# A change to a kernel

A Trainium2 kernel in raw Bass. Each change is traced through the code before it is run; then its result is given, and at the end why.

## The inputs

From the reference program:

~~~python
kernel_name = 'mk_macaron_d1_jaxref_r4_8cde1e'
~~~

The reference program's inputs, by name, type and shape:

~~~text
L0_attn_x: float32 [2, 2048, 256]
L0_attn_in_proj_w: float32 [1024, 256]
L0_attn_conv_w: float32 [512, 4]
L0_attn_conv_b: float32 [512]
L0_attn_x_proj_w: float32 [96, 512]
L0_attn_dt_proj_w: float32 [512, 64]
L0_attn_dt_proj_b: float32 [512]
L0_attn_A_log: float32 [512, 16]
L0_attn_D: float32 [512]
L0_attn_out_proj_w: float32 [256, 512]
L0_attn_c_fc_w: float32 [512, 256]
L0_attn_c_proj_w: float32 [256, 512]
L0_ffn_gate_w: float32 [8, 256]
L0_ffn_gate_b: float32 [8]
L0_ffn_W1: float32 [8, 256, 1024]
L0_ffn_b1: float32 [8, 1024]
L0_ffn_W2: float32 [8, 1024, 256]
L0_ffn_b2: float32 [8, 256]
~~~

## The kernel

This version passes the check below. Parts that the changes do not touch are left out, as marked.

~~~python
import math
import concourse.bass as bass
from concourse import mybir
from contextlib import ExitStack
FP32 = mybir.dt.float32
FP32R = mybir.dt.float32r
BF16 = mybir.dt.bfloat16
U32 = mybir.dt.uint32
ALU = mybir.AluOpType
ACT = mybir.ActivationFunctionType
AX = mybir.AxisListType
P = 128
TOKENS, D = 4096, 256
BATCH = 2
TT = TOKENS // P
DK = D // P
EXPERTS, FF, TOPK = 8, 1024, 2
CAP = 640
ROWS_E = TOPK * CAP
BLOCKS = EXPERTS * ROWS_E // P
CH = 256
CPE = ROWS_E // CH
CHT = CH // P
# ... lines 24 to 27 left out
LN_EPS = 1e-5
RMS_EPS = 1.1920928955078125e-07
DI, DS, DC, DR = 512, 16, 4, 64
EK = DI // P
CT = 512
CTT = CT // P
MCH = TOKENS // CT
# ... lines 35 to 37 left out
W_OUT = W_DT + DI
W_FC = W_OUT + EK * D
W_PJ = W_FC + DK * 2 * D
W_ALL = W_PJ + EK * D
C_CW, C_CB, C_DB, C_D, C_AL, C_ALL = 0, 4, 5, 6, 7, 7 + DS
def sem_maker(nc, C, tag):
    def get(name, own=False):
        full = f"{tag}_{name}" if own else f"{tag[0]}_{name}"
        if full not in C["sems"]:
            C["sems"][full] = C["whole"].enter_context(nc.semaphore(full))
# ... lines 48 to 51 left out
def chain(eng, sem, before=0):
    count = [0]
    def link(instruction):
        count[0] += 1
# ... lines 56 to 61 stand in the diff
        sem, sb = sem_maker(nc, C, tag), buf_maker(nc, ctx, tag)
        st = sb("stats", [P, TT, 6])
        small = sb("small", [P, 6, TT])
        mean, rstd, dif, mhalf = small[:, 0, :], small[:, 1, :], small[:, 2, :], small[:, 3, :]
        NX = 4
        xn = sb("xn", [P, NX, 4, D])
        xnT = sb("xnT", [P, 2, DK, 4 * P])
        lg = sb("lg", [P, TT, EXPERTS])
        pr = sb("pr", [P, TT, EXPERTS])
# ... lines 71 to 77 stand in the diff
        inc = sb("inc", [P, TOPK, TT, EXPERTS])
        zcol = sb("zcol", [P, TT])
        base = sb("base", [P, TOPK, EXPERTS])
        kept = sb("kept", [P, TOPK, EXPERTS])
        slot = sb("slot", [P, TOPK, TT])
        count_i = sb("count_i", [P, P], mybir.dt.int32)
        number_i = sb("number_i", [P, TOPK, TT], mybir.dt.int32)
# ... lines 85 to 90 left out
        low_u = sb("low_u", [P, TOPK, TT], U32)
        low = sb("low", [P, TOPK, TT])
        high = sb("high", [P, TOPK, TT])
        masks = sb("masks", [P, 2, TOPK * TT], mybir.dt.int32)
        GT, NH = 4, 4
        inlow = sb("inlow", [P, NH, GT, TOPK, P], BF16)
        hot = sb("hot", [P, NH, TOPK, GT, BLOCKS])
# ... lines 98 to 104 stand in the diff
        dch, var_ok, rstd_ok = sem("dch"), sem("var_ok"), sem("rstd_ok")
        xn_ok, tp_ok, xnT_ok, lgp_ok, lg_ok = sem("xn_ok"), sem("tp_ok"), sem("xnT_ok"), sem("lgp_ok"), sem("lg_ok")
        sh_ok, ex_ok, ohb_ok, cum_ok = sem("sh_ok"), sem("ex_ok"), sem("ohb_ok"), sem("cum_ok")
        xn_out, xn_free = [sem(f"xn_out{g}") for g in range(NX)], sem("xn_free")
        counted, place_ok, block_ok = sem("counted"), sem("place_ok"), sem("block_ok")
        apart_ok, abs_ok = sem("apart_ok"), sem("abs_ok")
        hot_ok, hot_used, tab_ok = sem("hot_ok"), sem("hot_used"), sem("tab_ok")
        XN0, HU0 = NX, NH
        TP0, LG0 = NX, 2
        block = ctx.enter_context(nc.Block())
        QUARTERS, HALVES = 4, 2
        Q = TT // QUARTERS
        @block.sync
        def _(sp):
            if x_dram is not None:
                for q in range(4):
                    sp.dma_start(X[:, q * Q:(q + 1) * Q, :],
                                 x_dram[q * Q * P:(q + 1) * Q * P, :].rearrange("(t p) d -> p t d", p=P)).then_inc(x_in[q], 16)
            def store(h):
                for g in range(NX):
# ... lines 125 to 142 stand in the diff
                sp.dma_start(sums[q * Q * P:(q + 1) * Q * P, :].rearrange("(t p) d -> p t d", p=P),
                             X[:, q * Q:(q + 1) * Q, :]).then_inc(based, 16)
            sp.wait_ge(w_ok, 1)
            sp.dma_start(xrows[:, D:D + TOPK].rearrange("(t p) c -> p t c", p=P), halves[:, :, :]).then_inc(w_out, 16)
            sp.wait_ge(based, 16 * QUARTERS)
            sp.wait_ge(w_out, 16)
        @block.vector
        def _(dve):
            V = nc.vector
            link = chain(dve, dch)
            V.memset(zrow[:, :], 0.0).then_inc(zero_set, 1)
            V.memset(mhalf, -0.5)
            V.memset(zcol[:, :], 1.0)
# ... lines 156 to 163 stand in the diff
                                       mean[:, bass.ds(t, 1)], rstd[:, bass.ds(t, 1)], ALU.subtract, ALU.mult)
            def statistics(q):
                dve.wait_ge(x_ready, q + 1)
                for a in range(Q):
                    t = bass.ds(q * Q + a, 1)
                    last = V.bn_stats(st[:, t, :].rearrange("p o s -> p (o s)"), X[:, t, :].rearrange("p o d -> p (o d)"))
                LINKS = 6
                slink = chain(dve, stat_ok, q * LINKS)
                slink(last)
                qs = bass.ds(q * Q, Q)
                m, rs, df, s = mean[:, qs], rstd[:, qs], dif[:, qs], st[:, qs, :]
                V.tensor_tensor(m, s[:, :, 1], s[:, :, 4], ALU.add)
                V.tensor_tensor(df, s[:, :, 1], s[:, :, 4], ALU.subtract)
                slink(V.tensor_tensor(rs, s[:, :, 2], s[:, :, 5], ALU.add))
                slink(V.tensor_scalar(m, m, 0.5, None, ALU.mult))
                slink(V.tensor_tensor(df, df, df, ALU.mult))
                slink(V.tensor_scalar(df, df, 0.25, LN_EPS, ALU.mult, ALU.add))
                slink(V.scalar_tensor_tensor(rs, rs, 1.0 / D, df, ALU.mult, ALU.add))
                dve.sem_inc(var_ok, 1)
            def norm(h, quarter):
                dve.wait_ge(rstd_ok, h * 2 + (quarter + 1))
                for g in (2 * quarter, 2 * quarter + 1):
                    dve.wait_ge(xn_free, h * NX + (g + 1))
                    dve.wait_ge(tp_ok, h * NX + (g + 1))
# ... lines 188 to 217 stand in the diff
            f = lambda a: a[:, :, :, :].rearrange("p c t e -> p (c t e)")
            link(V.tensor_copy(f(tot), PS[:, 1, :]))
            for c in range(TOPK):
                for e in range(EXPERTS):
                    last = V.tensor_tensor_scan(inc[:, c, :, e], zcol[:, :], tot[:, c, :, e], 0.0, ALU.mult, ALU.add)
            link(last)
            link(V.tensor_tensor(f(pos), PS[:, 0, :], f(inc), ALU.add))
# ... lines 225 to 244 left out
            dve.sem_inc(place_ok, 1)
            dve.wait_ge(counted, 2)
# ... lines 247 to 268 left out
            both = masks[:, 1, 0:1].bitcast(U32).to_broadcast([P, BLOCKS])
            V.tensor_tensor(R["token"][:, :], R["dest"][:, :], both, ALU.bitwise_and)
        @block.gpsimd
        def _(gp):
            G = nc.gpsimd
            G.iota(count_i[:, :], pattern=[[1, P]], base=0, channel_multiplier=0)
            G.iota(part_i[:, :], pattern=[[0, 1]], base=0, channel_multiplier=1)
            G.iota(number_i[:, :, :], pattern=[[TT, TOPK], [1, TT]], base=1, channel_multiplier=0).then_inc(counted, 1)
            gp.wait_ge(counted, 1)
            G.tensor_copy(count[:, :], count_i[:, :])
# ... lines 279 to 285 stand in the diff
            gp.wait_ge(place_ok, 1)
            for i in range(TT // (NH * GT)):
                for g in range(NH):
                    gp.wait_ge(hot_used, i * NH + (g + 1))
                    for c in range(TOPK):
                        t = bass.ds(i * (NH * GT) + g * GT, GT)
                        last = G.tensor_tensor(hot[:, g, c, :, :], count[:, 0:BLOCKS].unsqueeze(1).to_broadcast([P, GT, BLOCKS]),
                                               high[:, c, t].unsqueeze(2).to_broadcast([P, GT, BLOCKS]), ALU.subtract)
# ... lines 294 to 311 stand in the diff
                    one = hot[:, g, :, :, :].rearrange("p c a s -> p (c a) s")
                    nc.scalar.activation(one, one, ACT.Abs).then_inc(abs_ok, 1)
                    act.wait_ge(abs_ok, i * (2 * NH) + (2 * g + 1))
                    nc.scalar.activation(one, one, ACT.Relu, scale=-1.0, bias=1.0).then_inc(abs_ok, 1)
                    act.wait_ge(abs_ok, i * (2 * NH) + (2 * g + 2))
                    nc.scalar.activation(inblock[:, g, :, :, 1, :].rearrange("p c a s -> p (c a) s"), one, ACT.Copy,
                                         scale=part_no[:, :]).then_inc(block_ok, 1)
        @block.tensor
# ... lines 320 to 326 stand in the diff
                        for k in range(DK):
                            for a in range(4):
                                last = nc.tensor.transpose(PS[:, 2 * g + k, a * P:(a + 1) * P],
                                                           xn[:, pair + g, a, k * P:(k + 1) * P], C["ident"][:, :])
                        last.then_inc(tp_ok, 1)
                    for g in range(2):
                        pe.wait_ge(xnT_ok, h * NX + (pair + g + 1))
                        pe.wait_ge(lg_ok, h * NX + (pair + g + 1))
# ... lines 335 to 339 left out
                        last.then_inc(lgp_ok, 1)
# ... lines 341 to 343 left out
            nc.tensor.matmul(PS[:, 1, :], C["onesb"][:, :], ohf, start=True, stop=True).then_inc(cum_ok, 1)
            pe.sem_inc(hot_used, HU0)
            pe.wait_ge(zero_set, 1)
            both = PS[:, 2, 0:2 * BLOCKS]
# ... lines 348 to 364 left out
def experts(nc, tag, C, PS, R, raw, xrows, sums, W1, W2, b2):
    ctx = ExitStack()
    with ctx:
        sem, sb = sem_maker(nc, C, tag), buf_maker(nc, ctx, tag)
# ... lines 369 to 398 left out
        def chunks(eng, step):
# ... lines 400 to 429 left out
        def _(gp):
# ... lines 431 to 437 left out
            def column(buffer, c, t):
                at = (c % CPE) * CHT + t
# ... lines 440 to 478 left out
        def _(pe):
            M = nc.tensor.matmul
            pe.sem_inc(y_ok, Y0)
            def turn(i, c, first=False):
# ... lines 483 to 517 left out
            def down_products(c, w):
                for t in range(CHT):
                    ts = slice(t * P, (t + 1) * P)
# ... lines 521 to 572 left out
        def _(dve):
# ... lines 574 to 609 left out
            def out(i, c):
# ... lines 611 to 614 left out
                V.tensor_tensor(ysb[:, c % CPE, :, :], PS[:, B_Y + c % 2, :].rearrange("p (t d) -> p t d", t=CHT),
                                b2.unsqueeze(1).to_broadcast([P, CHT, D]), ALU.add).then_inc(yb_ok, 1)
# ... lines 617 to 627 left out
            def step(i, c, last):
# ... lines 629 to 634 left out
                dve.wait_ge(y_ok, i * TURN + (c + Y0))
                if not (last and c + 1 >= TURN):
                    hidden(*((i, c + 1) if c + 1 < TURN else (i + 1, c + 1 - TURN)))
                out(i, c)
# ... lines 639 to 645 stand in the diff
        MW = sb("MW", [P, W_ALL])
        mc = sb("mc", [P, EK, C_ALL])
        A = sb("A", [P, EK, DS])
        skip = sb("skip", [P, EK, P])
        taps = sb("taps", [P, EK, DC, P])
        mask = sb("mask", [P, MCH + 1], U32)
        fmask = sb("fmask", [P, MCH + 1])
# ... lines 653 to 656 left out
        mhalf = sb("mhalf", [P, 2, 2 * CTT])
        eps = sb("eps", [P, CTT])
        XI = sb("XI", [P, EK, DC - 1 + CT])
        U = sb("U", [P, 2, EK, CT])
        TH = sb("TH", [P, 6, CT])
        T3 = TH[:, 0:EK, :]
        def hid(e, n=1):
            at = e + 4 if e < 2 else e
            return TH[:, at:at + n, :]
        xrT = sb("xrT", [P, DK, CT])
        hT = sb("hT", [P, DK, CT])
# ... lines 668 to 670 left out
        SZ = sb("SZ", [P, 2, CTT, DI])
        YT = sb("YT", [P, 2, CT])
        DT = sb("DT", [P, EK, CT])
        DTU = sb("DTU", [P, EK, CT])
# ... lines 675 to 683 left out
        w_in, mc_in, dch, a_raw, a_ok, diag_ok = (sem(n) for n in ("w_in", "mc_in", "dch", "a_raw", "a_ok", "diag_ok"))
        var_ok, pow_ok, stat_ok, w_in2 = (sem(n) for n in ("var_ok", "pow_ok", "stat_ok", "w_in2"))
        CALLS = [(0, 1), (1, 1)] + [(n, 2) for n in range(2, MCH, 2)]
        landed, stat_ch = [sem(f"landed{n}") for n in range(len(CALLS))], sem("stat_ch")
        f_w, f_r = sem("f_w"), sem("f_r")
        b_w, b_r = ([sem(f"{n}{b}") for b in range(2)] for n in ("b_w", "b_r"))
        xr_ok, tail_ok, u_ok, sz_ok, joined = sem("xr_ok"), sem("tail_ok"), sem("u_ok"), sem("sz_ok"), sem("joined")
        sp_exp, sp_ln, dt_ok, dtu_ok = (sem(n) for n in ("sp_exp", "sp_ln", "dt_ok", "dtu_ok"))
        bc_out = sem("bc_out")
        b_in, c_in = ([sem(f"{n}_in{b}") for b in range(NBC)] for n in "bc")
        dA_ok, dB_ok, scanned, g_ok, p_ok, g_read, kept, p_kept = (sem(n) for n in (
            "dA_ok", "dB_ok", "scanned", "g_ok", "p_ok", "g_read", "kept", "p_kept"))
# ... lines 696 to 701 stand in the diff
        STEPS = PAIRS * DS
        def on_pool(n, j):
            return j == 1 and n % 4 == 1
# ... lines 705 to 709 left out
        def wait_product(eng, k, n, j):
            signal, each, so_far = product(n % STEPS, j)
            eng.wait_ge(signal, k * each + (so_far if n >= 0 else so_far - each))
# ... lines 713 to 717 left out
        LATE = {
# ... lines 719 to 722 left out
        EARLY = {
# ... lines 724 to 739 left out
        def uses(turn, bank):
            late, early, back = turn not in ("end",), turn in ("first", "mid"), turn in ("mid", "last", "end")
            return [use for use in RING if BANK[use] == bank and (
                (late and use in LATE) or (early and use in EARLY) or (back and use in BACK))]
        def so_far(use, k):
            turn = k if use in LATE else k - 1 if use in EARLY else k + 1
# ... lines 746 to 764 left out
        def wait_written(eng, use, k):
            if in_first(use, k):
                eng.wait_ge(f_w, F_FIRST[use] + 1)
            else:
                b, n = so_far(use, k)
                eng.wait_ge(b_w[b], n + 1)
        def wait_read(eng, k, *wanted, into=None):
            if in_first(wanted[0], k):
                eng.wait_ge(f_r, max(F_FIRST[use] for use in wanted) + 1)
                return
            for b in range(2):
                of_bank = [use for use in wanted if BANK[use] == b]
                if of_bank and not (into and BANK[into] == b):
                    eng.wait_ge(b_r[b], so_far(max(of_bank, key=RING.index), k)[1] + 1)
        def written(use, k):
            return f_w if in_first(use, k) else b_w[BANK[use]]
# ... lines 781 to 787 stand in the diff
            for k in range(1, MCH - 1):
                turn(k, k % 2, True, True)
# ... lines 790 to 795 stand in the diff
                if LATE[p][engine] == n:
                    front(p, k, par)
            for p in EARLY:
                if EARLY[p][engine] == n and has_front:
                    front(p, k + 1, 1 - par)
# ... lines 801 to 808 left out
        def _(sp):
            def load_sums(call):
                n, chunks = CALLS[call]
                sp.dma_start(X[:, n * CTT:(n + chunks) * CTT, :],
                             sums[n * CT:(n + chunks) * CT, :].rearrange("(t p) d -> p t d", p=P)).then_inc(landed[call], 16)
            load_sums(0)
            sp.dma_start(mc[:, :, :], mamba_c).then_inc(mc_in, 16)
            sp.dma_start(MW[:, 0:W_XP], mamba_w[:, 0:W_XP]).then_inc(w_in, 16)
            load_sums(1)
            sp.dma_start(MW[:, W_XP:], mamba_w[:, W_XP:]).then_inc(w_in2, 16)
            for call in range(2, len(CALLS)):
                load_sums(call)
            def load(k, p, s):
                n = p * DS + s
                for j, landed in ((0, b_in), (1, c_in)):
                    if n >= NBC or not is_first(k):
                        if j == 0:
                            sp.wait_ge(dB_ok, k * STEPS + (n - NBC + 1))
                        else:
                            if on_pool((n - NBC) % STEPS, 1):
                                wait_product(sp, k, n - NBC, 1)
                                sp.sem_inc(c_free, 1)
                            wait_product(sp, k, n - NBC, 0 if on_pool((n - NBC) % STEPS, 1) else 1)
                    src = bc_dram[bass.ds(k, 1), j, s:s + 1, :].rearrange("o q t -> (o q) t")
                    sp.dma_start(BC[:, s % NBC, j, :], src.to_broadcast([P, CT])).then_inc(landed[s % NBC], 16)
# ... lines 834 to 837 left out
            def front(p, k, par):
                if p == ("xp", 0):
                    send(k)
            def turn(k, par, has_front, has_back):
                sp.wait_ge(bc_out, k * 16 + 16)
                for p in range(PAIRS):
                    for s in range(DS):
                        load(k, p, s)
# ... lines 846 to 851 stand in the diff
            pe.wait_ge(w_in, 16)
            def wait_free(use, k):
                if in_first(use, k):
# ... lines 855 to 867 left out
                    last = nc.tensor.transpose(bank(p, k)[:, a * P:(a + 1) * P], YT[:, e % 2, a * P:(a + 1) * P], C["ident"][:, :])
                return last
            def front(p, k, par):
# ... lines 871 to 877 left out
                        last = nc.tensor.transpose(bank(p, k)[:, t * P:(t + 1) * P], XR[:, t, n * P:(n + 1) * P], C["ident"][:, :])
# ... lines 879 to 904 left out
            def back(p, k, par):
# ... lines 906 to 911 left out
                elif kind in ("out", "pj"):
                    at, src = (W_OUT, lambda e: T3[:, e:e + 1, :]) if kind == "out" else (W_PJ, hid)
# ... lines 914 to 929 left out
                        last = nc.tensor.transpose(bank(p, k)[:, t * P:(t + 1) * P], XR[:, t, n * P:(n + 1) * P], C["ident"][:, :])
                elif kind == "fc":
                    wait_read(pe, k, ("hT", 0), ("hT", 1), into=p)
# ... lines 933 to 935 left out
            def turn(k, par, has_front, has_back):
                for p in range(PAIRS):
                    for s in range(DS):
                        n = p * DS + s
                        items(ON_PE, n, k, par, has_front, has_back, front, back)
                        if s == 0:
# ... lines 942 to 946 left out
                            for j in range(2):
                                for a in range(CTT):
                                    ts = slice(a * P, (a + 1) * P)
                                    M(PS[:, B_Y + j, ts], U[:, par, 2 * p + j, ts], skip[:, 2 * p + j, :], start=(a == 0), stop=False)
                        for j in range(2):
                            wait_product(pe, k, n, j)
                            for a in range(CTT):
                                ts = slice(a * P, (a + 1) * P)
# ... lines 955 to 961 stand in the diff
                return nc.scalar.activation(out, in_, func, **kw)
            def exp_set():
                act.preload_act_table_set("natural_log_exp_and_others")
            act.wait_ge(mc_in, 16)
            exp_set()
            F(A[:, :, :], mc[:, :, C_AL:C_AL + DS], ACT.Exp).then_inc(a_raw, 1)
# ... lines 968 to 971 left out
            def front(p, k, par):
# ... lines 973 to 980 left out
                elif kind == "T":
                    F(xrT[:, n, :], bank(p, k), ACT.Copy).then_inc(read(p, k), 1)
                    if n == 1 and not is_first(k):
                        F(XI[:, :, 0:DC - 1], XI[:, :, CT:], ACT.Copy, scale=fmask[:, bass.ds(k, 1)]).then_inc(tail_ok, 1)
                elif kind == "x":
                    act.wait_ge(tail_ok, k + 1)
                    F(XI[:, n, DC - 1:], bank(p, k), ACT.Copy).then_inc(read(p, k), 1)
# ... lines 988 to 1033 left out
            def back(p, k, par):
# ... lines 1035 to 1065 left out
            def decay(k, p, s):
# ... lines 1067 to 1071 left out
                for j in range(2):
# ... lines 1073 to 1079 left out
                    F(state(n, j), DT[:, e, :], ACT.Exp, scale=A[:, e, s:s + 1]).then_inc(dA_ok, 1)
            def keep(k, p, s):
                n = p * DS + s
                F(ST[:, s, 2 * p + 1:2 * p + 2], HS[:, CT - 1:CT], ACT.Copy, scale=fmask[:, bass.ds(k + 1, 1)]).then_inc(p_kept, 1)
            def turn(k, par, has_front, has_back):
# ... lines 1085 to 1087 left out
                for p in range(PAIRS):
                    for s in range(DS):
# ... lines 1090 to 1092 left out
                        elif has_front:
                            decay(k + 1, 0, n + AHEAD - STEPS)
                        if on_pool(n, 1):
                            keep(k, p, s)
                        items(ON_ACT, n, k, par, has_front, has_back, front, back)
# ... lines 1098 to 1103 stand in the diff
            gp.sem_inc(xa_ok, XA0)
            def factors(call, n, chunks):
                sl = bass.ds(n * CTT, chunks * CTT)
                gp.wait_ge(var_ok, call + 1)
                G_.tensor_tensor(tk[:, 1:3, sl], tk[:, 1:3, sl], mhalf[:, :, 0:chunks * CTT], ALU.pow).then_inc(pow_ok, 1)
                gp.wait_ge(pow_ok, call * 3 + 1)
                G_.tensor_tensor(rrms[:, sl], rrms[:, sl], rstd[:, sl], ALU.mult).then_inc(pow_ok, 1)
                G_.tensor_tensor(shift[:, sl], nmean[:, sl], rstd[:, sl], ALU.mult).then_inc(pow_ok, 1)
                gp.wait_ge(pow_ok, call * 3 + 3)
                G_.tensor_tensor(rshift[:, sl], nmean[:, sl], rrms[:, sl], ALU.mult).then_inc(stat_ok, chunks)
            for call, (n, chunks) in enumerate(CALLS):
                factors(call, n, chunks)
            def front(p, k, par):
                kind, n = p
                es = slice(2 * n, 2 * n + 2)
                if kind == "add":
                    gp.wait_ge(sp_ln, k * 2 + (n + 1))
                    G_.tensor_tensor(DT[:, es, :], DT[:, es, :], sp1[:, :, :], ALU.add).then_inc(dt_ok, 1)
                elif kind == "du":
                    gp.wait_ge(u_ok, k + 1)
                    gp.wait_ge(dt_ok, k * 2 + (n + 1))
                    G_.tensor_tensor(DTU[:, es, :], DT[:, es, :], U[:, par, es, :], ALU.mult).then_inc(dtu_ok, 1)
            def back(p, k, par):
                kind, n = p
                if kind == "v":
                    gp.wait_ge(sq_ok, k + 1)
                    G_.tensor_tensor(ssq[:, :], ssq[:, :], eps[:, :], ALU.add).then_inc(v_ok, 1)
                    gp.wait_ge(v_ok, k + 1)
                    G_.tensor_tensor(ssq[:, :], ssq[:, :], mhalf[:, 0, 0:CTT], ALU.pow).then_inc(rs_ok, 1)
                elif kind == "xa":
# ... lines 1134 to 1139 stand in the diff
                if not (is_first(k) and n < NG):
                    gp.wait_ge(g_read, k * STEPS + (n - NG + 1))
                G_.tensor_tensor(G[:, n % NG, 1, :], HS[:, :], BC[:, n % NBC, 1, :], ALU.mult).then_inc(p_ok, 1)
            def turn(k, par, has_front, has_back):
                for p in range(PAIRS):
                    es = slice(2 * p, 2 * p + 2)
                    gp.wait_ge(dtu_ok, k * 2 + (p + 1))
                    for s in range(DS):
                        n = p * DS + s
                        gp.wait_ge(b_in[s % NBC], k * (16 * STEPS // NBC) + 16 * (n // NBC + 1))
                        if not (is_first(k) and n < 2):
                            gp.wait_ge(scanned, k * (2 * STEPS) + (2 * n - 2))
                        G_.tensor_tensor(dB[:, s % 2, :, :], DTU[:, es, :], BC[:, s % NBC, 0:1, :].to_broadcast([P, 2, CT]),
                                         ALU.mult).then_inc(dB_ok, 1)
# ... lines 1154 to 1160 stand in the diff
            link = chain(dve, dch)
            V.memset(mhalf[:, :, :], -0.5)
            V.memset(eps[:, :], RMS_EPS)
            link(V.memset(fmask[:, :], 1.0))
            link(V.memset(mask[:, :].bitcast(mybir.dt.int32), -1))
            V.memset(ST[:, :, :], 0.0)
            V.memset(XI[:, :, 0:DC - 1], 0.0).then_inc(tail_ok, 1)
# ... lines 1168 to 1170 left out
            def tile(k, t, n=1):
                x = X[:, bass.ds(k * CTT + t, n), :]
                return x.rearrange("p o d -> p (o d)") if n == 1 else x
            LINKS = 10
            def statistics(call, n, chunks):
                slink = chain(dve, stat_ch, call * LINKS)
                dve.wait_ge(landed[call], 16)
                for t in range(chunks * CTT):
                    last = V.bn_stats(st[:, t, :], tile(n, t))
                slink(last)
                w = chunks * CTT
                mn, rs, rr = (a[:, bass.ds(n * CTT, w)] for a in (nmean, rstd, rrms))
                v, dif, s = var[:, 0, 0:w], var[:, 1, 0:w], st[:, 0:w, :]
                V.tensor_tensor(mn, s[:, :, 1], s[:, :, 4], ALU.add)
                V.tensor_tensor(dif, s[:, :, 1], s[:, :, 4], ALU.subtract)
                slink(V.tensor_tensor(v, s[:, :, 2], s[:, :, 5], ALU.add))
                slink(V.tensor_scalar(mn, mn, -0.5, None, ALU.mult))
                slink(V.tensor_tensor(dif, dif, dif, ALU.mult))
                slink(V.tensor_scalar(dif, dif, 0.25, None, ALU.mult))
                slink(V.scalar_tensor_tensor(v, v, 1.0 / D, dif, ALU.mult, ALU.add))
                slink(V.tensor_scalar(rs, v, LN_EPS, None, ALU.add))
                slink(V.reciprocal(rr, rs))
                slink(V.tensor_tensor(rr, rr, v, ALU.mult))
                slink(V.tensor_scalar(rr, rr, RMS_EPS, None, ALU.add))
                dve.sem_inc(var_ok, 1)
# ... lines 1196 to 1199 left out
                        V.tensor_scalar(taps[:, e, t, :], C["ident"][:, :], mc[:, e, C_CW + t:C_CW + t + 1], None, ALU.mult)
                    last = V.tensor_scalar(skip[:, e, :], C["ident"][:, :], mc[:, e, C_D:C_D + 1], None, ALU.mult)
# ... lines 1202 to 1208 left out
            def gated(k, p, par):
# ... lines 1210 to 1216 left out
                V.tensor_tensor(YT[:, :, :].rearrange(apart, d=P), PS[:, B_Y:B_Y + 2, :].rearrange(apart, d=P),
                                SZ[:, par, :, 2 * p * P:(2 * p + 2) * P].rearrange("p a (j d) -> p j a d", d=P), ALU.mult).then_inc(yz_ok, 1)
            def turn(k, par, has_front, has_back):
                for p in range(PAIRS):
                    for s in range(DS):
                        n = p * DS + s
                        for j in range(2):
# ... lines 1224 to 1231 left out
                            V.tensor_tensor_scan(HS[:, :] if on_pool(n, j) else state(n, j), state(n, j), dB[:, s % 2, j, :], ST[:, s, e:e + 1],
                                                 ALU.mult, ALU.add).then_inc(scanned, 1)
                        if n == 0 and has_back:
                            gated(k - 1, 1, 1 - par)
                        def weigh(j):
                            dve.wait_ge(scanned, k * (2 * STEPS) + (2 * n + j + 1))
                            V.tensor_tensor(G[:, n % NG, j, :], state(n, j), BC[:, s % NBC, 1, :], ALU.mult).then_inc(g_ok, 1)
# ... lines 1239 to 1244 left out
                        at = B_H + 2 * (n % AHEAD)
                        V.tensor_tensor(ST[:, s, 2 * p:2 * p + last].bitcast(U32), PS[:, at:at + last, CT - 1].bitcast(U32),
                                        mask[:, bass.ds(k + 1, 1)].to_broadcast([P, last]), ALU.bitwise_and).then_inc(kept, 1)
                        if not on_pool(n, 1):
                            weigh(1)
# ... lines 1250 to 1255 stand in the diff
        keep = buf_maker(nc, ctx, "keep")
        X = keep("X", [P, TT, D])
        C = {
            "whole": ctx, "sems": {},
# ... lines 1260 to 1265 stand in the diff
        sums = nc.dram_tensor("sums", (TOKENS, D), FP32, kind="Internal").ap()
# ... lines 1267 to 1273 stand in the diff
    ctx = ExitStack()
    with ctx:
        sb = buf_maker(nc, ctx, f"layer{n}")
        R = dict(token=sb("token", [P, BLOCKS], U32), dest=sb("dest", [P, BLOCKS], U32),
                 rows=sb("rows", [P, EXPERTS], U32), pick=sb("pick", [P, BLOCKS, TOPK]))
# ... lines 1279 to 1281 left out
def clear(nc, C, tags):
    numbers = sorted(h.num for name, h in C["sems"].items() if name.split("_")[0] in tags)
    with nc.Block() as block:
        @block.gpsimd
        def _(gp):
            start = 0
            for n in range(1, len(numbers) + 1):
                if n == len(numbers) or numbers[n] != numbers[n - 1] + 1:
                    gp.sem_clear(range(numbers[start], numbers[n - 1] + 1))
                    start = n
def setup(nc, C, gate, gate_b, b1):
    ctx = ExitStack()
    with ctx:
        sem = sem_maker(nc, C, "s")
        loaded, made = sem("loaded"), sem("made")
# ... lines 1297 to 1299 left out
        def _(sp):
            sp.dma_start(C["gate"][:, :, :], gate).then_inc(loaded, 16)
            sp.dma_start(C["gb"][:, :], gate_b.to_broadcast([P, EXPERTS])).then_inc(loaded, 16)
# ... lines 1303 to 1317 left out
            G.tensor_copy(C["rank"][:, :], ints[:, 0, :])
# ... lines 1319 to 1335 left out
        "gate": tiles(g("L0_ffn_gate_w").T),
# ... lines 1337 to 1344 left out
        "mamba_c": tiles(np.concatenate([
            g("L0_attn_conv_w"), g("L0_attn_conv_b")[:, None], g("L0_attn_dt_proj_b")[:, None], g("L0_attn_D")[:, None],
            g("L0_attn_A_log")], axis=1)),
# ... lines 1348 to 1357 left out
~~~

## The check

Each version is built for the chip and then run in the instruction-level simulator with its race detector on. The run must end, and the outputs must be finite and agree with the reference within bounds. A version can fail by a data race, a semaphore race, a deadlock, NaN or inf, wrong values, a read of memory that it has not written, or a refusal by the build. The simulator fills memory that was never written with NaN and refuses most reads of bytes that still belong to an earlier tile.

## Change 1, to the kernel above

~~~diff
--- before.py
+++ after.py
@@ -56,6 +56,26 @@
         instruction.then_inc(sem, 1)
         eng.wait_ge(sem, before + count[0])
     return link
+def choose(V, dve, link, C, B, ts, shifted, exp_ok, calls):
+    n = ts.stop - ts.start
+    bc = lambda a: a.unsqueeze(2).to_broadcast([P, n, EXPERTS])
+    lg, pr, w1, red, oh, top = B["lg"][:, ts, :], B["pr"][:, ts, :], B["w1"][:, ts, :], B["red"][:, :, ts], B["oh"][:, :, ts, :], B["top"][:, :, ts]
+    link(V.tensor_reduce(red[:, 0, :], lg, AX.X, ALU.max))
+    V.tensor_tensor(lg, lg, bc(red[:, 0, :]), ALU.subtract).then_inc(shifted, 1)
+    dve.wait_ge(exp_ok, calls)
+    link(V.tensor_reduce(red[:, 1, :], lg, AX.X, ALU.add))
+    link(V.reciprocal(red[:, 1, :], red[:, 1, :]))
+    link(V.tensor_tensor(pr, lg, bc(red[:, 1, :]), ALU.mult))
+    rank = C["rank"][:, :].unsqueeze(1).to_broadcast([P, n, EXPERTS])
+    for c in range(TOPK):
+        wc = top[:, c, :]
+        link(V.tensor_reduce(wc, pr, AX.X, ALU.max))
+        link(V.tensor_tensor(w1, pr, bc(wc), ALU.is_equal))
+        link(V.tensor_tensor(w1, w1, rank, ALU.mult))
+        link(V.tensor_reduce(red[:, 2, :], w1, AX.X, ALU.max))
+        link(V.tensor_tensor(oh[:, c, :, :], w1, bc(red[:, 2, :]), ALU.is_equal))
+        if c == 0:
+            link(V.scalar_tensor_tensor(pr, oh[:, 0, :, :], -2.0, pr, ALU.mult, ALU.add))
 def route(nc, tag, X, C, PS, R, raw, W1, W2, xrows, sums, x_dram):
     ctx = ExitStack()
     with ctx:
@@ -71,7 +91,7 @@
         w1 = sb("w1", [P, TT, EXPERTS])
         w2 = sb("w2", [P, TT, EXPERTS])
         red = sb("red", [P, 4, TT])
-        oh = sb("oh", [P, TOPK, TT, EXPERTS])
+        oh, top = C["oh"], C["top"]
         ohb = sb("ohb", [P, TOPK, TT, EXPERTS], BF16)
         pos = sb("pos", [P, TOPK, TT, EXPERTS])
         tot = sb("tot", [P, TOPK, TT, EXPERTS])
@@ -98,7 +118,6 @@
         inblock = sb("inblock", [P, NH, TOPK, GT, 2, BLOCKS], BF16)
         tab = sb("tab", [P, 3, BLOCKS])
         zrow = sb("zrow", [P, 2 * BLOCKS], BF16)
-        top = sb("top", [P, TOPK, TT])
         halves = sb("halves", [P, TT, TOPK])
         x_in, x_ready, stat_ok = [sem(f"x_in{q}") for q in range(4)], sem("x_ready"), sem("stat_ok")
         zero_set, w_ok, w_out, based = sem("zero_set"), sem("w_ok"), sem("w_out"), sem("based")
@@ -125,18 +144,18 @@
                     sp.wait_ge(xn_ok, h * NX + (g + 1))
                     sp.dma_start(xrows[bass.ds(h * (NX * 4 * P) + g * 4 * P, 4 * P), 0:D].rearrange("(t p) d -> p t d", p=P),
                                  xn[:, g, :, :]).then_inc(xn_out[g], 16)
-            for h in range(HALVES):
-                for q in (2 * h, 2 * h + 1):
-                    if x_dram is not None:
+            if x_dram is not None:
+                for h in range(HALVES):
+                    for q in (2 * h, 2 * h + 1):
                         sp.wait_ge(x_in[q], 16)
                         sp.sem_inc(x_ready, 1)
-                if h > 0:
-                    for g in range(NX):
-                        sp.wait_ge(xn_out[g], h * 16)
-                        sp.sem_inc(xn_free, 1)
-                store(h)
-            for g in range(NX):
-                sp.wait_ge(xn_out[g], HALVES * 16)
+                    if h > 0:
+                        for g in range(NX):
+                            sp.wait_ge(xn_out[g], h * 16)
+                            sp.sem_inc(xn_free, 1)
+                    store(h)
+                for g in range(NX):
+                    sp.wait_ge(xn_out[g], HALVES * 16)
             for q in range(4):
                 load_quarter(sp, W1, W2, raw, 0, q).then_inc(sem_maker(nc, C, "e" + tag[1])(f"wraw{q}"), 16)
             for q in range(QUARTERS):
@@ -156,8 +175,6 @@
             V.memset(masks[:, 0, :], P - 1)
             V.memset(masks[:, 1, :], TOKENS - 1)
             dve.sem_inc(xn_free, XN0)
-            if x_dram is None:
-                dve.sem_inc(x_ready, QUARTERS)
             link(V.memset(red[:, 0, :], 0.0))
             def normed(out, t):
                 return V.tensor_scalar(out, X[:, bass.ds(t, 1), :].rearrange("p o d -> p (o d)"),
@@ -188,30 +205,16 @@
                     for a in range(4):
                         last = normed(xn[:, g, a, :], h * (2 * Q) + (g * 4 + a))
                     last.then_inc(xn_ok, 1)
-            for h in range(HALVES):
-                statistics(h * 2)
-                statistics(h * 2 + 1)
-                norm(h, 0)
-                norm(h, 1)
-            dve.wait_ge(lg_ok, TT // 4 + LG0)
-            link(V.tensor_tensor(lg[:, :, :], lg[:, :, :], C["gb"][:, :].unsqueeze(1).to_broadcast([P, TT, EXPERTS]), ALU.add))
             bc = lambda a: a.unsqueeze(2).to_broadcast([P, TT, EXPERTS])
-            link(V.tensor_reduce(red[:, 0, :], lg[:, :, :], AX.X, ALU.max))
-            V.tensor_tensor(lg[:, :, :], lg[:, :, :], bc(red[:, 0, :]), ALU.subtract).then_inc(sh_ok, 1)
-            dve.wait_ge(ex_ok, 1)
-            link(V.tensor_reduce(red[:, 1, :], lg[:, :, :], AX.X, ALU.add))
-            link(V.reciprocal(red[:, 1, :], red[:, 1, :]))
-            link(V.tensor_tensor(pr[:, :, :], lg[:, :, :], bc(red[:, 1, :]), ALU.mult))
-            rank = C["rank"][:, :].unsqueeze(1).to_broadcast([P, TT, EXPERTS])
-            for c in range(TOPK):
-                wc = top[:, c, :]
-                link(V.tensor_reduce(wc, pr[:, :, :], AX.X, ALU.max))
-                link(V.tensor_tensor(w1[:, :, :], pr[:, :, :], bc(wc), ALU.is_equal))
-                link(V.tensor_tensor(w1[:, :, :], w1[:, :, :], rank, ALU.mult))
-                link(V.tensor_reduce(red[:, 2, :], w1[:, :, :], AX.X, ALU.max))
-                link(V.tensor_tensor(oh[:, c, :, :], w1[:, :, :], bc(red[:, 2, :]), ALU.is_equal))
-                if c == 0:
-                    link(V.scalar_tensor_tensor(pr[:, :, :], oh[:, 0, :, :], -2.0, pr[:, :, :], ALU.mult, ALU.add))
+            if x_dram is not None:
+                for h in range(HALVES):
+                    statistics(h * 2)
+                    statistics(h * 2 + 1)
+                    norm(h, 0)
+                    norm(h, 1)
+                dve.wait_ge(lg_ok, TT // 4 + LG0)
+                link(V.tensor_tensor(lg[:, :, :], lg[:, :, :], C["gb"][:, :].unsqueeze(1).to_broadcast([P, TT, EXPERTS]), ALU.add))
+                choose(V, dve, link, C, dict(lg=lg, pr=pr, w1=w1, red=red, oh=oh, top=top), slice(0, TT), sh_ok, ex_ok, 1)
             V.tensor_copy(ohb[:, :, :, :], oh[:, :, :, :]).then_inc(ohb_ok, 1)
             V.tensor_scalar(halves[:, :, :].rearrange("p t c -> p c t"), top[:, :, :], 0.5, None, ALU.mult).then_inc(w_ok, 1)
             dve.wait_ge(cum_ok, 1)
@@ -279,7 +282,7 @@
             G.tensor_copy(count_b[:, :], count_i[:, :])
             G.tensor_copy(part_no[:, :], part_i[:, :])
             G.tensor_copy(tile_no[:, :, :], number_i[:, :, :]).then_inc(counted, 1)
-            for q in range(QUARTERS):
+            for q in range(QUARTERS if x_dram is not None else 0):
                 gp.wait_ge(var_ok, q + 1)
                 rs = rstd[:, bass.ds(q * Q, Q)]
                 G.tensor_tensor(rs, rs, mhalf[:, 0:Q], ALU.pow).then_inc(rstd_ok, 1)
@@ -294,18 +297,19 @@
                     last.then_inc(apart_ok, 1)
         @block.scalar
         def _(act):
-            for h in range(HALVES):
-                for pair in range(0, NX, 2):
-                    for g in range(2):
-                        act.wait_ge(tp_ok, h * NX + (pair + g + 1 + TP0))
-                        nc.scalar.activation(xnT[:, g, :, :], PS[:, 2 * g:2 * g + 2, :], ACT.Copy).then_inc(xnT_ok, 1)
-                    for g in range(2):
-                        act.wait_ge(lgp_ok, h * NX + (pair + g + 1))
-                        nc.scalar.activation(lg[:, bass.ds(h * (NX * 4) + (pair + g) * 4, 4), :],
-                                             PS[:, 4 + g, 0:4 * EXPERTS].rearrange("p (t e) -> p t e", e=EXPERTS),
-                                             ACT.Copy).then_inc(lg_ok, 1)
-            act.wait_ge(sh_ok, 1)
-            nc.scalar.activation(lg[:, :, :], lg[:, :, :], ACT.Exp).then_inc(ex_ok, 1)
+            if x_dram is not None:
+                for h in range(HALVES):
+                    for pair in range(0, NX, 2):
+                        for g in range(2):
+                            act.wait_ge(tp_ok, h * NX + (pair + g + 1 + TP0))
+                            nc.scalar.activation(xnT[:, g, :, :], PS[:, 2 * g:2 * g + 2, :], ACT.Copy).then_inc(xnT_ok, 1)
+                        for g in range(2):
+                            act.wait_ge(lgp_ok, h * NX + (pair + g + 1))
+                            nc.scalar.activation(lg[:, bass.ds(h * (NX * 4) + (pair + g) * 4, 4), :],
+                                                 PS[:, 4 + g, 0:4 * EXPERTS].rearrange("p (t e) -> p t e", e=EXPERTS),
+                                                 ACT.Copy).then_inc(lg_ok, 1)
+                act.wait_ge(sh_ok, 1)
+                nc.scalar.activation(lg[:, :, :], lg[:, :, :], ACT.Exp).then_inc(ex_ok, 1)
             for i in range(TT // (NH * GT)):
                 for g in range(NH):
                     act.wait_ge(apart_ok, i * NH + (g + 1))
@@ -320,7 +324,7 @@
         def _(pe):
             pe.sem_inc(tp_ok, TP0)
             pe.sem_inc(lg_ok, LG0)
-            for h in range(HALVES):
+            for h in range(HALVES if x_dram is not None else 0):
                 for pair in range(0, NX, 2):
                     for g in range(2):
                         pe.wait_ge(xn_ok, h * NX + (pair + g + 1))
@@ -639,7 +643,7 @@
                 if j >= 1 and not (last and e2 == 1):
                     split_w(*((1, i) if e2 == 0 else (0, i + 1)), j - 1)
             chunks(dve, step)
-def mamba(nc, X, C, PS, sums, mamba_w, mamba_c, bc_dram):
+def mamba(nc, X, C, PS, sums, mamba_w, mamba_c, bc_dram, xrows):
     ctx = ExitStack()
     with ctx:
         sem, sb = sem_maker(nc, C, "m"), buf_maker(nc, ctx, "m")
@@ -696,6 +700,27 @@
         c_free = sem("c_free")
         yz_ok, xn_ok, sq_ok, v_ok, rs_ok, hr_ok, q_ok, xa_ok = (sem(n) for n in (
             "yz_ok", "xn_ok", "sq_ok", "v_ok", "rs_ok", "hr_ok", "q_ok", "xa_ok"))
+        spare = [SZ[:, 0, a, :] for a in range(CTT)]
+        by_tile = lambda a, w: a[:, 0:TT * w].rearrange("p (t e) -> p t e", e=w)
+        r_lg, r_pr, r_w1 = (by_tile(spare[a], EXPERTS) for a in range(3))
+        r_st = by_tile(spare[3], 6)
+        r_small = spare[0][:, TT * EXPERTS:TT * EXPERTS + 3 * TT].rearrange("p (n t) -> p n t", t=TT)
+        r_mean, r_rstd, r_dif = (r_small[:, n, :] for n in range(3))
+        r_red = spare[1][:, TT * EXPERTS:TT * EXPERTS + 3 * TT].rearrange("p (n t) -> p n t", t=TT)
+        ROW_HOME = [(U, 0), (U, 1), (DTU, None), (DT, None)]
+        def r_rows(c, t):
+            home, par = ROW_HOME[c // 2]
+            at = (c % 2) * 2 + t // 2
+            both = home[:, at, :] if par is None else home[:, par, at, :]
+            return both[:, (t % 2) * D:(t % 2 + 1) * D]
+        def r_turned(c):
+            return xrT[:, :, :] if c % 2 == 0 else XI[:, 0:DK, 0:CT]
+        r_chain, r_var, r_pow, r_xn, r_T, r_xT, r_l, r_lg_ok = (sem(n) for n in (
+            "r_chain", "r_var", "r_pow", "r_xn", "r_T", "r_xT", "r_l", "r_lg_ok"))
+        r_shift, r_exp, r_out, r_dch = (sem(n) for n in ("r_shift", "r_exp", "r_out", "r_dch"))
+        R_T, R_L = (2, 4), (6, 7)
+        GROUPS = [slice(0, 4 * CTT), slice(4 * CTT, 7 * CTT), slice(7 * CTT, TT)]
+        CHOSEN = [slice(0, 4 * CTT), slice(4 * CTT, TT)]
         block = ctx.enter_context(nc.Block())
         B_H, B_Y, AHEAD = 2, 6, 2
         PAIRS = EK // 2
@@ -781,7 +806,7 @@
         def read(use, k):
             return f_r if in_first(use, k) else b_r[BANK[use]]
         SEND_AT = 26
-        def run(eng, turn, front, back, last_yz):
+        def run(eng, turn, front, back, last_yz, between=lambda p: None):
             for p in FIRST:
                 front(p, 0, 0)
             turn(0, 0, True, False)
@@ -790,6 +815,7 @@
             turn(MCH - 1, 1, False, True)
             last_yz()
             for p in BACK:
+                between(p)
                 back(p, MCH - 1, 1)
         def items(engine, n, k, par, has_front, has_back, front, back):
             for p in LATE:
@@ -846,6 +872,15 @@
                         if p * DS + s == SEND_AT and has_front:
                             send(k + 1)
             run(sp, turn, front, lambda p, k, par: None, lambda: None)
+            for c in range(MCH):
+                sp.wait_ge(r_xn, c + 1)
+                for h in range(2):
+                    home, par = ROW_HOME[c // 2]
+                    at = (c % 2) * 2 + h
+                    both = home[:, at, :] if par is None else home[:, par, at, :]
+                    sp.dma_start(xrows[c * CT + h * 2 * P:c * CT + (h + 1) * 2 * P, 0:D].rearrange("(t p) d -> p t d", p=P),
+                                 both.rearrange("p (t d) -> p t d", d=D)).then_inc(r_out, 16)
+            sp.wait_ge(r_out, MCH * 2 * 16)
         @block.tensor
         def _(pe):
             M = nc.tensor.matmul
@@ -955,7 +990,44 @@
                                 last = M(PS[:, B_Y + j, ts], G[:, n % NG, j, ts], C["ident"][:, :], is_transpose=True,
                                          start=False, stop=(s == DS - 1 and a == CTT - 1))
                         last.then_inc(g_read, 1)
-            run(pe, turn, front, back, lambda: None)
+            def rows_turned(c):
+                pe.wait_ge(r_xn, c + 1)
+                if c >= 2:
+                    pe.wait_ge(r_xT, c - 1)
+                for d in range(DK):
+                    for t in range(CTT):
+                        last = nc.tensor.transpose(PS[:, R_T[c % 2] + d, t * P:(t + 1) * P], r_rows(c, t)[:, d * P:(d + 1) * P], C["ident"][:, :])
+                last.then_inc(r_T, 1)
+            def logits(c):
+                pe.wait_ge(r_xT, c + 1)
+                if c >= 2:
+                    pe.wait_ge(r_lg_ok, c - 1)
+                for t in range(CTT):
+                    for d in range(DK):
+                        last = M(PS[:, R_L[c % 2], t * EXPERTS:(t + 1) * EXPERTS], r_turned(c)[:, d, t * P:(t + 1) * P], C["gate"][:, d, :],
+                                 start=(d == 0), stop=(d == DK - 1))
+                last.then_inc(r_l, 1)
+            def between(p):
+                if p == ("hT", 0):
+                    rows_turned(0)
+                    rows_turned(1)
+                    logits(0)
+                    rows_turned(2)
+                    logits(1)
+                    logits(2)
+                elif p == ("fc", 0):
+                    rows_turned(3)
+                elif p == ("pj", 0):
+                    logits(3)
+            run(pe, turn, front, back, lambda: None, between)
+            rows_turned(4)
+            rows_turned(5)
+            logits(4)
+            rows_turned(6)
+            logits(5)
+            logits(6)
+            rows_turned(7)
+            logits(7)
         @block.scalar
         def _(act):
             def F(out, in_, func, **kw):
@@ -1098,6 +1170,9 @@
                         if n == LATE["sz", 0][ON_ACT] and not has_front:
                             exp_set()
             run(act, turn, front, back, lambda: None)
+            for n, ts in enumerate(CHOSEN):
+                act.wait_ge(r_shift, n + 1)
+                F(r_lg[:, ts, :], r_lg[:, ts, :], ACT.Exp).then_inc(r_exp, 1)
         @block.gpsimd
         def _(gp):
             G_ = nc.gpsimd
@@ -1134,6 +1209,16 @@
                     wait_read(gp, k, ("out", n))
                     x = X[:, bass.ds(k * CTT + 2 * n, 2), :]
                     G_.tensor_tensor(x, x, XP[:, 2 * n:2 * n + 2, :], ALU.add).then_inc(xa_ok, 1)
+            def power(n):
+                ts = GROUPS[n]
+                gp.wait_ge(r_var, n + 1)
+                G_.tensor_tensor(r_rstd[:, ts], r_rstd[:, ts], mhalf[:, :, :].rearrange("p a b -> p (a b)")[:, 0:ts.stop - ts.start],
+                                 ALU.pow).then_inc(r_pow, 1)
+            def between(p):
+                if p == ("v", 0):
+                    power(0)
+                elif p == ("xa", 1):
+                    power(1)
             def weigh(k, n):
                 gp.wait_ge(scanned, k * (2 * STEPS) + (2 * n + 2))
                 gp.wait_ge(c_in[n % NBC], k * (16 * STEPS // NBC) + 16 * (n // NBC + 1))
@@ -1154,7 +1239,8 @@
                         if n >= 2 and on_pool(n - 2, 1):
                             weigh(k, n - 2)
                         items(ON_POOL, n, k, par, has_front, has_back, front, back)
-            run(gp, turn, front, back, lambda: None)
+            run(gp, turn, front, back, lambda: None, between)
+            power(2)
         @block.vector
         def _(dve):
             V = nc.vector
@@ -1250,6 +1336,73 @@
                         if n == DS:
                             gated(k, 0, par)
             run(dve, turn, lambda p, k, par: None, lambda p, k, par: None, lambda: gated(MCH - 1, 1, 1))
+            R_LINKS = 6
+            def row_statistics(n, ts):
+                rlink = chain(dve, r_chain, n * R_LINKS)
+                for t in range(ts.start, ts.stop):
+                    if t == 6 * CTT:
+                        wait_read(dve, 6, ("pj", 0), ("pj", 1))
+                    elif t >= 7 * CTT and t % 2 == 0:
+                        wait_read(dve, 7, ("pj", t // 2 % 2))
+                    last = V.bn_stats(r_st[:, t, :], tile(t // CTT, t % CTT))
+                rlink(last)
+                m, rs, df, s = r_mean[:, ts], r_rstd[:, ts], r_dif[:, ts], r_st[:, ts, :]
+                V.tensor_tensor(m, s[:, :, 1], s[:, :, 4], ALU.add)
+                V.tensor_tensor(df, s[:, :, 1], s[:, :, 4], ALU.subtract)
+                rlink(V.tensor_tensor(rs, s[:, :, 2], s[:, :, 5], ALU.add))
+                rlink(V.tensor_scalar(m, m, 0.5, None, ALU.mult))
+                rlink(V.tensor_tensor(df, df, df, ALU.mult))
+                rlink(V.tensor_scalar(df, df, 0.25, LN_EPS, ALU.mult, ALU.add))
+                rlink(V.scalar_tensor_tensor(rs, rs, 1.0 / D, df, ALU.mult, ALU.add))
+                dve.sem_inc(r_var, 1)
+            def normal_rows(c):
+                dve.wait_ge(r_pow, 1 if c < 4 else 2 if c < 7 else 3)
+                for a in range(CTT):
+                    t = c * CTT + a
+                    last = V.tensor_scalar(r_rows(c, a), tile(c, a), r_mean[:, t:t + 1], r_rstd[:, t:t + 1], ALU.subtract, ALU.mult)
+                last.then_inc(r_xn, 1)
+            def turned(c):
+                dve.wait_ge(r_T, c + 1)
+                if c >= 2:
+                    dve.wait_ge(r_l, c - 1)
+                V.tensor_copy(r_turned(c), PS[:, R_T[c % 2]:R_T[c % 2] + DK, :]).then_inc(r_xT, 1)
+            def take_logits(c):
+                dve.wait_ge(r_l, c + 1)
+                V.tensor_tensor(r_lg[:, c * CTT:(c + 1) * CTT, :], PS[:, R_L[c % 2], 0:CTT * EXPERTS].rearrange("p (t e) -> p t e", e=EXPERTS),
+                                C["gb"][:, :].unsqueeze(1).to_broadcast([P, CTT, EXPERTS]), ALU.add).then_inc(r_lg_ok, 1)
+            rlink = chain(dve, r_dch)
+            kinds = dict(lg=r_lg, pr=r_pr, w1=r_w1, red=r_red, oh=C["oh"], top=C["top"])
+            def chosen(n, chunks):
+                dve.wait_ge(r_lg_ok, chunks)
+                choose(V, dve, rlink, C, kinds, CHOSEN[n], r_shift, r_exp, n + 1)
+            row_statistics(0, GROUPS[0])
+            row_statistics(1, GROUPS[1])
+            for c in range(3):
+                normal_rows(c)
+            turned(0)
+            normal_rows(3)
+            turned(1)
+            take_logits(0)
+            turned(2)
+            take_logits(1)
+            normal_rows(4)
+            take_logits(2)
+            turned(3)
+            normal_rows(5)
+            normal_rows(6)
+            take_logits(3)
+            chosen(0, 4)
+            row_statistics(2, GROUPS[2])
+            turned(4)
+            turned(5)
+            normal_rows(7)
+            take_logits(4)
+            turned(6)
+            take_logits(5)
+            take_logits(6)
+            turned(7)
+            take_logits(7)
+            chosen(1, 8)
 def build(nc, x, gate, gate_b, b1, b2, w1, w2, mamba_w, mamba_c, out):
     ctx = ExitStack()
     with ctx:
@@ -1260,6 +1413,7 @@
             "ident": keep("ident", [P, P]), "upper": keep("upper", [P, P], BF16), "onesb": keep("onesb", [P, P], BF16),
             "gate": keep("gate", [P, DK, EXPERTS]), "gb": keep("gb", [P, EXPERTS]), "rank": keep("rank", [P, EXPERTS]),
             "region": keep("region", [P, EXPERTS]), "b1": keep("b1", [P, EXPERTS * FK]),
+            "oh": keep("oh", [P, TOPK, TT, EXPERTS]), "top": keep("top", [P, TOPK, TT]),
         }
         PS = ctx.enter_context(nc.psum_tensor("PS", [P, 8, 512], FP32))
         xrows = nc.dram_tensor("xrows", (TOKENS, D + TOPK), FP32, kind="Internal").ap()
@@ -1267,7 +1421,7 @@
         setup(nc, C, gate, gate_b, b1)
         tokens_to_experts(nc, "0", X, C, PS, xrows, sums, w1, w2, b2, x)
         bc_dram = nc.dram_tensor("bc_rows", (MCH, 2, DS, CT), FP32, kind="Internal").ap()
-        mamba(nc, X, C, PS, sums, mamba_w, mamba_c, bc_dram)
+        mamba(nc, X, C, PS, sums, mamba_w, mamba_c, bc_dram, xrows)
         clear(nc, C, ("r", "e"))
         tokens_to_experts(nc, "1", X, C, PS, xrows, out, w1, w2, b2, None)
 def tokens_to_experts(nc, n, X, C, PS, xrows, sums, w1, w2, b2, x_dram):
~~~

### Trace

1. Hunks in order.
- `choose`: the softmax and top-2 code as a function of a tile slice.
- `oh`, `top` move to `C`; the local `top` is dropped.
- `route` SP, DVE, Pool, ACT, PE: the norm, transpose and logit parts run only when `x_dram` is given; `dve.sem_inc(x_ready, QUARTERS)` goes.
- `mamba` gains `xrows`, scratch in `SZ[:, 0]`, rows in `U`, `DTU`, `DT`, turned rows in `xrT`/`XI`, banks 2–5 and 6–7, twelve `r_*` semaphores.
- `run` gains `between`.
- SP stores the rows, PE transposes and multiplies, ACT takes Exp, Pool takes `pow`, DVE does the rest.
- `keep` grows by `oh` and `top`.

2. Waits removed with the layer-1 blocks. `x_ready` is waited on in `statistics`, now skipped. The hunk spans lines 125–142 and ends at `for q in range(QUARTERS):`; the next line is the printed `dma_start`, so the `sums` store has no `x_ready` wait. `var_ok`/`rstd_ok`, `xn_ok`/`tp_ok`, `lgp_ok`/`lg_ok` and `sh_ok`/`ex_ok` lose producer and consumer together. The presets on `xn_free`, `tp_ok`, `lg_ok` stay without a waiter. `ohb` and `halves` read `C["oh"]` and `C["top"]`, which `chosen(0, 4)` writes for tiles 0–15 and `chosen(1, 8)` for 16–31, so both are fully written.

3. Shapes. Each `spare[a]` has 512 columns. `r_lg`, `r_pr`, `r_w1` take 0–255; `r_small` and `r_red` take 256–351; `r_st` takes 192. `choose` indexes `red` at 0, 1, 2, inside three rows. `mhalf` flattens to 2 × 8 = 16 columns, and the groups are 16, 12 and 4 wide. `r_rows(0, 0)` is `U[:, 0, 0, 0:256]`, `r_rows(3, 3)` is `U[:, 1, 3, 256:512]`, `r_rows(7, 3)` is `DT[:, 3, 256:512]`. The store for c = 3, h = 1 reads `U[:, 1, 3, :]` into rows 1792–2047, tiles 2 and 3 of chunk 3. The indices agree.

4. Are the borrowed buffers free? `SZ[:, 0]` is last read by `gated(k - 1, 1, 1 - par)` at k = 7, n = 0, on DVE itself, a whole turn of semaphore waits before `row_statistics(0)`. `U[:, 1]` is read by the `skip` matmuls and Pool's `du`; `DTU` by the `dB` product; `DT` by `decay`. Each feeds the scans and the Y sum that `gated(MCH - 1, 1, 1)` consumes, and `normal_rows` follows that on DVE. The wait lines of the scan and of `gated` are left out. Apart from DVE's opening `V.memset` of `XI`, `xrT` and `XI` appear only in `front` in the printed lines. Whether `XR` or `XP` alias any of these is in lines left out.

5. Is `X` final when `bn_stats` reads it? Tile 24 waits `wait_read(dve, 6, ("pj", 0), ("pj", 1))`; `so_far` maps a back use to turn k + 1 = 7. Tile 28 waits `pj` 14 % 2 = 0, tile 30 waits 15 % 2 = 1. Chunks 0–5 have no wait of their own. Their back steps ran in turn 6 or earlier, and DVE has since passed a full turn of products signalled by ACT, Pool and PE. The reader of `pj` is not printed. Pool's `xa` in the last back writes tiles 28–31 only, which DVE reads behind the `pj` waits.

6. PSUM. Banks 2–5 held the states (`B_H = 2`), banks 6–7 the Y sums; their last printed readers are on DVE before `normal_rows(0)`. `rows_turned(0)` waits `r_xn >= 1` and `logits(0)` waits `r_xT >= 1`. Reuse: `rows_turned(2)` overwrites banks 2–3 after `r_xT >= 1`; `rows_turned(7)` overwrites 4–5 after `r_xT >= 6`, which is `turned(5)`. `logits(2)` overwrites bank 6 after `r_lg_ok >= 1`; `logits(7)` bank 7 after `>= 6`. `turned(2)` overwrites `xrT` after `r_l >= 1`. The back ring uses `b in range(2)`, so it meets none of these banks. In `logits`, each tile's group runs d = 0, 1 to its end before the next `start`. The Trainium skill, "PSUM — Partial Sum Buffer", states that a first matmul clears bits and not data, so finished columns survive. `take_logits` has one PSUM input, and Pool touches only SBUF.

7. Can the new order lock? At `("hT", 0)` PE needs `r_xn` 1, 2; `r_xT` 1; `r_xn` 3; `r_xT` 2; `r_xT` 3 with `r_lg_ok` 1. DVE gives `r_xn` 1–3 after `r_pow >= 1`, then `turned(0)` on `r_T` 1, `turned(1)` on 2, `take_logits(0)` on `r_l` 1, `turned(2)` on `r_T` 3. All are met in that order. `normal_rows(4)` needs `power(1)`, which needs `r_var` 2, raised before any of this. `turned(3)` needs `r_T` 4 from `("fc", 0)`, which needs `r_xn` 4 and `r_xT` 2, both given. `logits(3)` at `("pj", 0)` needs `r_xT` 4. `chosen(0, 4)` then waits `r_exp >= 1`, which ACT gives only after its `run`; PE has no new wait between `logits(3)` and the `pj` products, so ACT finishes. In the tail, `rows_turned(4)` needs 5/3, `(5)` 6/4, `(6)` 7/5, `(7)` 8/6 for `r_xn`/`r_xT`. `normal_rows(7)` precedes `turned(6)`, and `power(2)` follows Pool's `run`. No cycle forms.

8. Can a wait be met by the wrong increment? `r_pow >= 1` means group 0 only if `("v", 0)` precedes `("xa", 1)` in `BACK`; that list is left out. `r_chain` counts six links per call, matching `R_LINKS = 6`, with bases 0, 6, 12. `rlink` on `r_dch` is one counter across both `choose` calls. Sixteen stores share `r_out`, and the sole wait is for the full 256, so partial counts do no harm. The new names begin `m_`, which `clear(nc, C, ("r", "e"))` does not touch, and they are used once.

9. Same-engine reads on DVE. `m` and `df` are written without a link, but the linked `rs` sum follows them before their first read. `chosen` waits `r_lg_ok >= chunks` before reducing `lg`, and each step in `choose` is linked or waits on `exp_ok`. ACT's Exp on tiles 0–15 ends before `take_logits(4)` is reached, since `choose` waits for it.

10. Values and space. The statistics, `LN_EPS`, `pow` by −0.5, `gate` and `gb` repeat the formulas of `route`. `keep` grows by 2048 + 256 = 2304 bytes a partition during `mamba` and `experts`; their totals cannot be formed from the printed lines.

11. Forecast. The printed lines show no certain fault. Open points, in rank: the unwaited read of `X` for chunks 0–5, which rests on a transitive order; the order of `v` and `xa` in `BACK`; the 2304 bytes. The riskiest new access is PE overwriting banks 2–5 and DVE overwriting `U`, `DTU`, `DT`. It is closed by `pe.wait_ge(r_xn, c + 1)` and by the place of `normal_rows` after `gated(MCH - 1, 1, 1)`. The version should pass.

Verdict before the run: it passes the check (chance of passing: 64 in 100).

### Result

The version failed with a data race.

~~~text
RaceCondition: Single-core race (core 0)
READ(r1_count) without proper synchronization with prior op WRITE(r1_count) which is Pool instruction #628, but this READ is only synchronized with Pool instructions through #627.
Prior Instruction I-22029 :  PL TensorCopy wait:S[r_counted]>=1 out=[dt.float32@r1_count_set:[[128, 128], [1, 128]]] in=[dt.int32@r1_count_i_set:[[128, 128], [1, 128]]] 
Current Instruction I-22035 :  PL TensorTensor wait:S[r_hot_used]>=1 out=[dt.float32@r1_hot_set:[[2560, 128], [1, 320]]] in=[dt.float32@r1_count_set:[[128, 128], [0, 4], [1, 80]], dt.float32@r1_high_set:[[64, 128], [1, 4], [0, 80]]] op=AluOpType.subtract 
~~~

## Trying a fix

The prior write is `G.tensor_copy(count[:, :], count_i[:, :])`, Pool instruction #628. The reader, whose own line shows `S[r_hot_used]>=1`, is the first `hot` subtract. #627 is the `number_i` iota, covered by `gp.wait_ge(counted, 1)`. The four copies end in `tile_no`, which raises `counted` to 2, but Pool never waits for 2. Before the change, each `pow` followed the copies, and `rstd_ok` carried their completion through DVE back to Pool by `place_ok`. With `x_dram` None, `range(QUARTERS if x_dram is not None else 0)` removes that path, and DVE's own `dve.wait_ge(counted, 2)` stands after its `place_ok` increment. Pool must therefore wait for `counted` 2 itself. One wait before the loop covers every subtract; ACT's `part_no` read follows through `apart_ok`.

~~~diff
--- before.py
+++ after.py
@@ -287,4 +287,5 @@
                 rs = rstd[:, bass.ds(q * Q, Q)]
                 G.tensor_tensor(rs, rs, mhalf[:, 0:Q], ALU.pow).then_inc(rstd_ok, 1)
+            gp.wait_ge(counted, 2)
             gp.wait_ge(place_ok, 1)
             for i in range(TT // (NH * GT)):
~~~

The `tile_no` copy raises `counted` to 2 behind the other three copies, so the wait puts #628 before all `hot` subtracts. Pool raises both counts before waiting, so no deadlock arises, and no increment exceeds 2. Layer 0 gets a wait that is already met; space is unchanged. The remaining risk is another ordering that the skipped layer-1 blocks supplied to left-out lines, or wrong values further on. The printed consumers have waits, so a pass is likely. Chance of passing: 87 in 100.

The patched version passed the check.

The pass confirms that a Pool wait for `counted` ≥ 2 supplies the missing order; the patched version was not run on a chip. The patch cures the fault and keeps all of the change. It gives up only Pool's freedom to pass its own `tile_no` copy before that copy completes. The wait could equally stand after the four copies, or DVE's `dve.wait_ge(counted, 2)` could move before `dve.sem_inc(place_ok, 1)`; neither was run. With the second, Pool would get the order through `place_ok`, so the sentence above that Pool must wait for `counted` 2 itself is too strong.

## Why change 1 failed

The message turns on this rule: a read on the same engine needs a semaphore path from its write or an explicit drain between the two, and program order alone does not count. Before the change the way from `rstd_ok` to `place_ok` was that path in both layers. In layer 1 after the change, the preset `pe.sem_inc(hot_used, HU0)` carries nothing about Pool's copies.

Harm on a chip is unclear. The Trainium skill, "GPSIMD Engine Reference", states that consecutive Pool instructions are no barrier between cores, with stale reads measured where a different core wrote the partitions. Here both accesses map partition to partition over all 128, so each core reads what it wrote itself. That is not the measured case, and the checker's rule is wider.

The trace in hindsight. Step 2 went wrong. It said that "`var_ok`/`rstd_ok`, `xn_ok`/`tp_ok`, `lgp_ok`/`lg_ok` and `sh_ok`/`ex_ok` lose producer and consumer together" and asked nothing more of them. That sentence is true as far as it goes, but the step assumed that these semaphores ordered only the data they were named for. No step looked at Pool's neighbours of the emptied loop, the `count` copy before it and the `hot` subtraction after it, although the printed lines showed both and every wait of Pool between them. DVE's lines 225 to 244, before its increment of `place_ok`, are left out; the message shows that they supply no path from the copy.

Step 11's forecast, "The version should pass", was therefore false. Its three open points lie in `mamba` and `keep`, which the patched version leaves unchanged; the check did not object to them.

To carry over. When a change skips a block that held a cross-engine round trip, list each access before it and each conflicting access after it, on the same engine as well as across engines. For each pair of compute instructions other than two on PE, find a remaining semaphore, or a chain of them, whose first increment follows the completion of the earlier access and whose last wait precedes the later one, or, on one engine, an explicit drain between the two.
